# A change to a kernel

A Trainium2 kernel in raw Bass. Each change is traced through the code before it is run; then its result is given, and at the end why.

## The inputs

From the reference program:

~~~python
kernel_name = 'mk_xattn_ffn_d1_seqx_r2_d0a17a'
~~~

The reference program's inputs, by name, type and shape:

~~~text
x: float32 [4, 1024, 1024]
ctx_2048: float32 [4, 1024, 1024]
mask_Bx1xS2_ff0: float32 [4, 1, 1024]
L0_ffn_router_w: float32 [32, 1024]
L0_ffn_e_bias: float32 [32]
L0_ffn_W_gate: float32 [32, 1024, 512]
L0_ffn_W_up: float32 [32, 1024, 512]
L0_ffn_W_down: float32 [32, 512, 1024]
L0_ffn_shared_gate: float32 [1024, 1024]
L0_ffn_shared_up: float32 [1024, 1024]
L0_ffn_shared_down: float32 [1024, 1024]
~~~

## The kernel

This version passes the check below. Parts that the changes do not touch are left out, as marked.

~~~python
from contextlib import ExitStack
import numpy as np
import concourse.bass as bass
from concourse import mybir
ALU = mybir.AluOpType
ACT = mybir.ActivationFunctionType
AX = mybir.AxisListType
F32 = mybir.dt.float32
F16 = mybir.dt.float16
BF16 = mybir.dt.bfloat16
I32 = mybir.dt.int32
U32 = mybir.dt.uint32
P = 128
LN_EPS = 1e-5
FP8_MAX = 448.0
EXPONENT_BITS = 0x7F800000
FP8_MIN_NORMAL = 2.0 ** -6
ROUNDER = 1.5 * 2.0 ** 20
LIFT = 2.0 ** 20
LIFTED_HALF_BIT = 0x00400000
LIFTED_MIN = FP8_MIN_NORMAL * ROUNDER
X_SCALE = 2.0 ** 10
W_SCALE = 2.0 ** 4
H_SCALE = 2.0 ** -2
UP_PROJ = 1.0 / (X_SCALE * W_SCALE)
DOWN_PROJ = 1.0 / (H_SCALE * W_SCALE)
NO_SLOT = 1.0e6
ROUTED_SCALE = 2.5
def moe_kernel(nc, x, ctx_in, mask, router_t, e_bias, w_gate, w_up, w_down, sh_gate, sh_up, sh_down, out,
               xn_dram, slot_dram):
    T, D = x.shape
    E = router_t.shape[1]
    SI = sh_gate.shape[1]
    I = SI // 2
    TOPK, NGRP, TOPG = 4, 8, 3
    EPG = E // NGRP
    C = -(-(5 * T) // (4 * E))
    HC = C // 2
    TC = C - P
    TQ = P // TC
    TD = D // TQ
    G = 256
    NT = G // P
    GROUPS = T // G
    KD = D // P
    KS = SI // P
    KI = I // P
    BATCH_TILES = 8
    HALF = 512
    CH = 4
    XCHUNKS = T // (CH * P)
    CCHUNKS = XCHUNKS - 2
    COLS = 2 * E
    with ExitStack() as stack:
        def sb(name, shape, dt):
            return stack.enter_context(nc.sbuf_tensor(name, shape, dt))
        def sem(name):
            return stack.enter_context(nc.semaphore(name))
        W = sb("W", [P, 49152], F16)
        BIG = sb("BIG", [P, 24576], BF16)
        X = sb("X", [P, 2 * NT * D], F32)
        FR = sb("FR", [P, 4096], F32)
        XT = sb("XT", [P, 2 * KD * G], F16)
        HH = sb("HH", [P, 2 * KS * G], F16)
        SG = sb("SG", [P, 5 * G], F32)
# ... lines 66 to 124 left out
        PS = [stack.enter_context(nc.psum_tensor(f"ps{i}", [P, 512], F32)) for i in range(8)]
        def wview(at, k, n):
            return W[:, at:at + k * n].rearrange("p (k n) -> p k n", k=k)
        SW = [[wview((2 * m + v) * 8192, 8, 1024) for v in range(2)] for m in range(3)]
        EW = [[[wview(b * 24576 + (2 * m + v) * 4096, KI if m == 2 else KD, D if m == 2 else I) for v in range(2)]
               for m in range(3)] for b in range(2)]
        p1_slot = [W[:, s * 8192:(s + 1) * 8192].bitcast(F32) for s in range(6)]
        sw_stage = [W[:, 32768 + 4096 * s:32768 + 4096 * (s + 1)].bitcast(F32) for s in range(4)]
        sd_stage = [BIG[:, 10240 + 2048 * s:10240 + 2048 * (s + 1)].bitcast(F32) for s in range(3)]
        ctx0 = [BIG[:, 8192 + 4096 * m:8192 + 4096 * (m + 1)].bitcast(F32) for m in range(4)]
        ctx_ring = [BIG[:, 16384 + 2048 * s:16384 + 2048 * (s + 1)].bitcast(F32) for s in range(2)]
        M_main = BIG[:, 22528:24576].bitcast(F32)
        lift_x = XT[:, :].bitcast(F32)
        lift_ctx = [HH[:, :].bitcast(F32), W[:, 24576:28672].bitcast(F32)]
        ew_stage = [BIG[:, 4096 * m:4096 * (m + 1)].bitcast(F32) for m in range(6)]
        xbuf = [X[:, b * NT * D:(b + 1) * NT * D].rearrange("p (t d) -> p t d", t=NT) for b in range(2)]
        xn = [FR[:, j * D:(j + 1) * D] for j in range(NT)]
        xqT = FR[:, 2048:3072].bitcast(BF16).rearrange("p (k t) -> p k t", k=KD)
        xq = [FR[:, 3072 + 512 * j:3072 + 512 * (j + 1)].bitcast(BF16) for j in range(NT)]
        xh = [FR[:, 3072 + 512 * j:3072 + 512 * (j + 1)].bitcast(F16) for j in range(NT)]
        xl = [BIG[:, 20480 + D * j:20480 + D * (j + 1)].bitcast(F16) for j in range(NT)]
        xT = [XT[:, v * KD * G:(v + 1) * KD * G].rearrange("p (k t) -> p k t", k=KD) for v in range(2)]
        hT = [HH[:, v * KS * G:(v + 1) * KS * G].rearrange("p (k t) -> p k t", k=KS) for v in range(2)]
        eT = [XT[:, v * KD * G:v * KD * G + KD * C].rearrange("p (k t) -> p k t", k=KD) for v in range(2)]
        ehT = [HH[:, v * KS * G:v * KS * G + KI * C].rearrange("p (k t) -> p k t", k=KI) for v in range(2)]
        sig = [SG[:, b * G:(b + 1) * G] for b in range(2)]
# ... lines 151 to 185 left out
        pool_step = sem("pool_step")
# ... lines 187 to 190 left out
        sw_hi, sw_lo, rw_hi, rw_lo = map(sem, ("sw_hi", "sw_lo", "rw_hi", "rw_lo"))
# ... lines 192 to 196 left out
        d_q, d_cq, d_x2, d_var, d_nb, d_xl, d_t, d_h, d_hl, d_out, d_picks, d_route, d_chain = map(
            sem, ("d_q", "d_cq", "d_x2", "d_var", "d_nb", "d_xl", "d_t", "d_h", "d_hl", "d_out", "d_picks",
                  "d_route", "d_chain"))
# ... lines 200 to 204 left out
        def wait(eng, s, value):
            if isinstance(value, int) and value <= 0:
                return
            eng.wait_ge(s, value)
        def settle(eng):
            eng.wait_ge(consts_ready, 2)
        def carry(engine, col):
            return engine.tensor_tensor(expo[:, col:col + 1], expo[:, 0:1], expo[:, 0:1], ALU.add)
        class Chain:
            def __init__(self, eng, s):
                self.eng, self.s, self.before, self.n = eng, s, 0, 0
            def do(self, ins):
                ins.then_inc(self.s, 1)
                self.n += 1
            def sync(self):
                self.eng.wait_ge(self.s, self.before + self.n)
            def link(self, ins):
                self.do(ins)
                self.sync()
            def close(self):
                self.before, self.n = self.before + self.n, 0
        SW_PIECES = [(m, k, 4, ih) for ih in range(2) for m in range(2) for k in (0, 4)]
        SW_PIECES += [(2, k, 2, nh) for nh in range(2) for k in (0, 2, 4, 6)]
        FIRST_SPLITS = [(4, 5), (6, 7), (), (), (), (8, 9), (10,), (11, 12), (13, 14, 15)]
        sw_dram = [sh_gate, sh_up, sh_down]
        LOADS = [("x", 0), ("b", 0), ("x", 1), ("x", 2), ("b", 1), ("x", 3), ("c", 0), ("x", 4), ("c", 1), ("x", 5),
                 ("c", 2), ("x", 6), ("c", 3), ("x", 7), ("c", 4), ("c", 5), ("b", 2), ("b", 3)]
        PEAKS = [("b", 0), ("x", 0), ("x", 1), ("b", 1), ("x", 2), ("c", 0), ("x", 3), ("c", 1), ("x", 4), ("c", 2),
                 ("x", 5), ("c", 3), ("x", 6), ("c", 4), ("c", 5), ("x", 7), ("b", 2), ("b", 3)]
        RING = [piece for piece in LOADS if piece[0] != "b"]
        RING_PEAKS = [piece for piece in PEAKS if piece[0] != "b"]
        def p1_at(piece):
            return RING.index(piece) % 6
        def p1_loads(piece):
            n = RING.index(piece)
            return sum(q[0] == "c" or q[1] > 1 for q in RING[n % 6:n + 1:6])
        def p1_freed(piece):
            return RING_PEAKS.index(piece) + 1
        def sw_slot(n):
            return (n % 4, sw_stage[n % 4]) if n < 8 else (4 + (n - 8) % 3, sd_stage[(n - 8) % 3])
        def sw_uses(n):
            return n // 4 + 1 if n < 8 else (n - 8) // 3 + 1
        def et_part(view, s):
            return view[:, 4 * s:4 * s + 4, 0:P] if s < 2 else view[:, :, P:C]
        def et_bank(s):
            return (PS[2 + s][:, :] if s < 2 else et_tail).rearrange("p (k t) -> p k t", k=4 if s < 2 else KD)
        def rows(dram, start, count):
            return dram[bass.ds(start, count), :]
        block = stack.enter_context(nc.Block())
        @block.sync
        def _(sp):
            def p1_load(piece):
                kind, c = piece
                n = RING.index(piece)
                if n > 5:
# ... lines 260 to 268 left out
            def c0_load(m):
                sp.dma_start(ctx0[m].rearrange("p (t d) -> p t d", t=2),
                             ctx_in[m * 256:(m + 1) * 256, :].rearrange("(t p) d -> p t d", p=P)).then_inc(ld_c0[m], 16)
            def sw_load(n):
                s, stage = sw_slot(n)
                if n < 8:
                    wait(sp, sw_lo, n - 3)
                elif n < 11:
                    wait(sp, d_cq, n - 6)
                else:
                    wait(sp, sw_lo, n - 2)
                m, k0, k, ih = SW_PIECES[n]
                sp.dma_start(stage.rearrange("p (k i) -> p k i", k=k),
                             sw_dram[m][k0 * P:(k0 + k) * P, ih * 512:(ih + 1) * 512]
                             .rearrange("(k p) i -> p k i", p=P)).then_inc(ld_sw[s], 16)
            def x_load(f, b):
                sp.dma_start(xbuf[b], rows(x, f * G, G).rearrange("(t p) d -> p t d", p=P)).then_inc(ld_x[b], 16)
            def ctx_load(t, slot):
                sp.dma_start(ctx_ring[slot], rows(ctx_in, t * P, P)).then_inc(ld_ctx[slot], 16)
# ... lines 288 to 307 left out
            def xn_stores(f):
                for j in range(NT):
                    wait(sp, a_xn, 2 * f + j + 1)
                    sp.dma_start(rows(xn_dram, f * G + j * P, P), xn[j]).then_inc(st_xn[j], 16)
            def xq_transposes(f):
                for j in range(NT):
                    sp.dma_start_transpose(xqT[:, :, j * P:(j + 1) * P], xq[j]).then_inc(t_xq, 16)
            def xn_stores_and_transposes(f):
                for v, ready in ((0, a_hi), (1, d_lo)):
                    sp.wait_ge(ready, 2 * f)
                    sp.dma_start(rows(xn_dram, f * G + v * P, P), xn[v]).then_inc(st_xn[v], 16)
                    for j in range(NT):
                        sp.dma_start_transpose(xT[v][:, :, j * P:(j + 1) * P], (xh, xl)[v][j]).then_inc(t_xn, 16)
            def group(g, r, front=True, ctx=2):
                first = isinstance(g, int) and g == 0
                if first:
                    sp.wait_ge(d_cq, 8)
                elif front:
                    wait(sp, st_out[1 - r], (g + r) * 16)
                    x_load(g + 1, 1 - r)
                if first:
                    sw_load(11)
                    sp.wait_ge(d_q, 4)
                    xq_transposes(1)
                    for n in range(12, 16):
                        sw_load(n)
                    xn_stores_and_transposes(1)
                if front and not first:
                    sp.wait_ge(d_q, 2 * g + 4)
                elif first:
                    sp.wait_ge(d_cq, 9)
                if ctx == 2:
                    ctx_load(2 * g + 10, 0)
                if front and not first:
                    xq_transposes(g + 1)
                if ctx == 2:
                    wait(sp, d_cq, 2 * g + 10)
                    ctx_load(2 * g + 11, 1)
                if front and not first:
                    xn_stores_and_transposes(g + 1)
                for j in range(NT):
                    wait(sp, d_out, 4 * g + 2 * j + 2)
                    sp.dma_start(rows(out, g * G + j * P, P), xbuf[r][:, j, :]).then_inc(st_out[r], 16)
# ... lines 351 to 358 left out
            def ew_load(e, m):
                src = rows((w_gate, w_up, w_down)[m // 2], (e * 2 + m % 2) * P, P)
                sp.dma_start(ew_stage[m], src).then_inc(ld_ew[m], 16)
# ... lines 362 to 380 left out
        def _(pool):
# ... lines 382 to 405 left out
            gp.tensor_copy(identb[:, :], identf[:, :]).then_inc(consts_ready, 2)
            pool.wait_ge(consts_ready, 2)
            for c in range(TQ):
                ch.link(gp.memset(quarter[c * TC:(c + 1) * TC, :], float(c)))
            for c in range(XCHUNKS):
                for h in range(2):
                    cols = slice(c * CH + 2 * h, c * CH + 2 * h + 2)
                    pool.wait_ge(x_sum, 2 * c + h + 1)
                    gp.tensor_scalar(xmean[:, cols], xsum[:, cols], -1.0 / D, None, ALU.mult).then_inc(x_mean, 1)
                cols = slice(c * CH, (c + 1) * CH)
                pool.wait_ge(x_square, 2 * c + 2)
                ch.link(gp.tensor_scalar(xvar[:, cols], xsq[:, cols], 1.0 / D, LN_EPS, ALU.mult, ALU.add))
                ch.link(gp.tensor_tensor(a1[:, cols], xvar[:, cols], expo[:, 0:CH], ALU.pow))
# ... lines 419 to 421 left out
            carry(gp, 2).then_inc(x_norm, 1)
            pool.wait_ge(amax_ready, 1)
            gp.tensor_tensor(sc1[:, 0:1], sc1[:, 0:1], root[:, :], ALU.pow).then_inc(x_root, 1)
            pool.wait_ge(x_norm, 1)
            def pool_carry(before):
                wait(pool, p_carry, before)
                carry(gp, 2).then_inc(p_carry, 1)
            def add_mask(f, b):
                pool.wait_ge(a_v, 2 * f + 2)
                pool_carry(2 * f - 1)
                row = rows(mask, f >> 2, 1).squeeze(0).partition_broadcast(P)
                gp.dma_start(xbuf[b], row.unsqueeze(1).to_broadcast([P, NT, D]), accum_op=ALU.add).then_inc(p_xm, 16)
            def rstd2(f):
                wait(pool, a_xn, 2 * f)
                for j in range(NT):
                    pool.wait_ge(d_var, 2 * f + j + 1)
                    gp.tensor_tensor(rs2[:, j:j + 1], ve2[:, j:j + 1], expo[:, 0:1], ALU.pow).then_inc(p_rs, 1)
            def fill_slots(g, front):
                pool.wait_ge(d_route, g + 1)
                pool_carry(2 * g + (2 if front else 1))
                for m in range(NT * TOPK):
                    gp.indirect_dma_start(out=slot_dram[:, :],
                                          out_offset=bass.IndirectOffsetOnAxis(ap=dest[:, m:m + 1], axis=0),
                                          in_=payload[:, m, :], in_offset=None,
                                          bounds_check=E * C - 1, oob_is_err=False).then_inc(st_slot, 16)
            add_mask(0, 0)
            rstd2(0)
            pool.wait_ge(st_init, 32)
            def group(g, r, front=True):
                if front:
                    add_mask(g + 1, 1 - r)
                    rstd2(g + 1)
                fill_slots(g, front)
            group(0, 0)
            group(1, 1)
            with pool.Fori(1, 5) as pair:
                group(pair * 2, 0)
                group(pair * 2 + 1, 1)
            for g in range(10, GROUPS):
                group(g, g % 2, front=g < GROUPS - 1)
            pool.wait_ge(ld_tab, 16 * (1 + TQ))
            tail = lambda view: view.rearrange("p (e u) -> p e u", u=2)[:, :, 1]
            main = lambda view: view.rearrange("p (e u) -> p e u", u=2)[:, :, 0]
# ... lines 465 to 475 left out
            SLOT_STEPS = ch.before
            def cols(e):
                return bass.ds(e * 2, 2)
            def gather(e, b, step, carries):
                gp.tensor_copy(gix[:, 2 * b:2 * b + 2], gidx[:, cols(e)]).then_inc(pool_step, 1)
                pool.wait_ge(pool_step, step)
                pool_carry(carries)
                for dst, src, u in ((xg[b], xn_dram, 0), (xgt[b], xn_quarters, 1)):
                    gp.indirect_dma_start(out=dst, out_offset=None, in_=src[:, :],
                                          in_offset=bass.IndirectOffsetOnAxis(ap=gix[:, 2 * b + u:2 * b + u + 1], axis=0),
                                          bounds_check=src.shape[0] - 1, oob_is_err=False).then_inc(ld_xg[b], 16)
            def scatter(e, b, step, carries):
                gp.tensor_copy(six[:, 2 * b:2 * b + 2], sidx[:, cols(e)]).then_inc(pool_step, 1)
                pool.wait_ge(pool_step, step)
                pool.wait_ge(x_y, e * 3 + 3)
                pool_carry(carries)
                for src, dst, u in ((ybuf[b], out, 0), (ytail[b], out_quarters, 1)):
                    gp.indirect_dma_start(out=dst[:, :],
                                          out_offset=bass.IndirectOffsetOnAxis(ap=six[:, 2 * b + u:2 * b + u + 1], axis=0),
                                          in_=src, in_offset=None, bounds_check=(T + C) * (TQ if u else 1) - 1,
                                          oob_is_err=True, compute_op=ALU.add).then_inc(st_y[b], 16)
            for j in range(NT):
                pool.wait_ge(st_xn[j], 16 * GROUPS)
            pool.wait_ge(d_lo, 2 * (GROUPS - 1))
            pool.wait_ge(t_xn, 64 * (GROUPS - 1))
            gather(0, 0, SLOT_STEPS + 1, 2 * GROUPS)
            gather(1, 1, SLOT_STEPS + 2, 2 * GROUPS + 1)
            for b in range(2):
                pool.wait_ge(st_out[b], 16 * GROUPS)
            def expert(e, b, more=True):
                if more:
                    steps, carries = e * 2 + (SLOT_STEPS + 2), e * 4 + (2 * GROUPS + 2)
                    pool.wait_ge(x_xt, e * 3 + 3)
                    pool_carry(carries)
                    gather(e + 2, b, steps + 1, carries + 1)
# ... lines 511 to 530 left out
        def _(act):
            ac = nc.scalar
            def split_hi(n):
                s, stage = sw_slot(n)
                act.wait_ge(ld_sw[s], 16 * sw_uses(n))
                if n == 0:
                    act.wait_ge(p1_done, XCHUNKS + CCHUNKS)
                if n == 8:
                    act.wait_ge(sw_lo, 8)
                m, k0, k, ih = SW_PIECES[n]
                ac.activation(SW[m][0][:, k0:k0 + k, ih * 512:(ih + 1) * 512],
                              stage.rearrange("p (k i) -> p k i", k=k), ACT.Copy, scale=W_SCALE).then_inc(sw_hi, 1)
            act.dma_start(rw_f, router_t.rearrange("(k p) e -> p k e", p=P)).then_inc(ld_small, 16)
            act.dma_start(bias_sb[:, :], e_bias.partition_broadcast(P)).then_inc(ld_small, 16)
            for c in range(XCHUNKS):
# ... lines 546 to 555 left out
                if c == 0:
                    act.wait_ge(ld_small, 32)
                    ac.activation(rw[:, :, 0:E], rw_f, ACT.Copy, scale=W_SCALE).then_inc(rw_hi, 1)
                for t in range(CH):
                    if t % 2 == 0:
# ... lines 561 to 565 left out
            def x_scaled(f, b):
                settle(act)
                act.wait_ge(ld_x[b], 16 * (f // 2 + 1) if isinstance(f, int) else (f - b) * 8 + 16)
                for j in range(NT):
                    settle(act)
# ... lines 571 to 576 left out
                    ac.activation(xn[j], xbuf[b][:, j, :], ACT.Identity, bias=b1[:, bass.ds(n, 1)],
                                  scale=a1[:, bass.ds(n, 1)]).then_inc(a_v, 1)
            def ctx_scaled(view):
                ac.activation(view, view, ACT.Copy, scale=sc1[:, 6:7]).then_inc(a_cv, 1)
            def xq_evac(f):
                wait(act, pe_xa, 4 * f)
                for j in range(NT):
                    act.wait_ge(pe_xq, 2 * f + j + 1)
                    ac.activation(xqT[:, :, j * P:(j + 1) * P],
                                  PS[6 + j][:, :].bitcast(BF16).rearrange("p (k t) -> p k t", k=KD),
                                  ACT.Copy).then_inc(a_xq, 1)
            def ln2(f, b):
                for j in range(NT):
                    act.wait_ge(d_nb, 2 * f + j + 1)
                    ac.activation(xn[j], xbuf[b][:, j, :], ACT.Identity, bias=nb2[:, j:j + 1],
                                  scale=rs2[:, j:j + 1]).then_inc(a_xn, 1)
            def xn_hi(f):
                for j in range(NT):
                    act.wait_ge(a_xn, 2 * f + j + 1)
                    ac.activation(xh[j], xn[j], ACT.Copy, scale=X_SCALE).then_inc(a_hi, 1)
            def xt_hi(f):
                for j in range(NT):
                    for h in range(2):
                        act.wait_ge(pe_xt, 4 * f + 2 * j + h + 1)
                        ac.activation(xT[0][:, 4 * h:4 * h + 4, j * P:(j + 1) * P],
                                      PS[6 + h][:, :].rearrange("p (k t) -> p k t", k=4), ACT.Copy,
                                      scale=X_SCALE).then_inc(a_xh, 1)
            def ctx0_scaled(m):
                if m > 1:
                    act.wait_ge(d_cq, 2 * m - 2)
                ctx_scaled(ctx0[m])
                act.wait_ge(a_cv, m + 1)
                ac.activation(lift_ctx[m % 2], ctx0[m], ACT.Copy, scale=LIFT).then_inc(a_lift, 1)
            act.wait_ge(st_init, 32)
            act.wait_ge(scales_ready, 1)
            x_scaled(0, 0)
            for j in range(NT):
                act.wait_ge(a_v, j + 1)
                ac.activation(lift_x[:, j * D:(j + 1) * D], xn[j], ACT.Copy, scale=LIFT).then_inc(a_lift, 1)
            act.wait_ge(scales_ready, 2)
            ctx0_scaled(0)
            ctx0_scaled(1)
            xq_evac(0)
            ctx0_scaled(2)
            ctx0_scaled(3)
            for n in range(4):
                split_hi(n)
            ln2(0, 0)
            xt_hi(0)
            def ring_scaled(slot, count):
                act.wait_ge(ld_ctx[slot], count)
                ctx_scaled(ctx_ring[slot])
            def group(g, r, front=True, ctx=2, weights=None):
                first = isinstance(g, int) and g == 0
                for ic in range(KS):
                    if first:
                        for n in FIRST_SPLITS[ic]:
                            split_hi(n)
                    act.wait_ge(pe_gu, 8 * g + ic + 1)
                    wait(act, d_t, 8 * g + (ic - 1 if ic > 1 else 0))
                    ac.activation(sig[ic % 2], PS[ic % 2][:, 0:G], ACT.Sigmoid, scale=UP_PROJ).then_inc(a_sig, 1)
                    act.wait_ge(d_h, 8 * g + ic + 1)
                    if ic == 0:
                        wait(act, pe_dn, 4 * g)
                    ac.activation(hT[0][:, ic, :], h32[ic % 2], ACT.Copy).then_inc(a_hh, 1)
                    if ic == 0:
                        act.wait_ge(pe_lg, g + 1)
                        ac.activation(lg[:, :], logit_ps, ACT.Copy, scale=UP_PROJ).then_inc(a_lg, 1)
                    if ic == 1:
                        act.wait_ge(pe_lt, g + 1)
                        wait(act, d_route, g)
                        ac.activation(s_sb[:, :, :], score_ps.rearrange("p (t e) -> p t e", t=NT),
                                      ACT.Sigmoid).then_inc(a_sc, 1)
                        if front:
                            x_scaled(g + 1, 1 - r)
                    if ctx and ic == 3:
                        ring_scaled(1, 16 * g + 16)
                    if first and ic == 5:
                        ring_scaled(0, 16)
                if ctx == 2 and not first:
                    ring_scaled(0, 16 * g + 32)
                if weights:
                    weights()
                if first:
                    for n in FIRST_SPLITS[KS]:
                        split_hi(n)
                if front:
                    ln2(g + 1, 1 - r)
                    xn_hi(g + 1)
                if first:
                    ring_scaled(0, 32)
# ... lines 668 to 689 left out
            def et_hi(e):
                for s in range(3):
                    act.wait_ge(x_xt, e * 3 + (s + 1))
                    ac.activation(et_part(eT[0], s), et_bank(s), ACT.Copy, scale=X_SCALE).then_inc(x_xh, 1)
# ... lines 694 to 700 left out
            def rows_out(e, b, u):
                settle(act)
                if u == 0:
                    wait(act, st_y[b], (e - b) * 16)
                act.wait_ge(x_dn, e * 3 + (u + 1))
                dst = ybuf[b][:, u * HALF:(u + 1) * HALF] if u < 2 else ytail[b]
                ac.activation(dst, PS[4 + u][:, :] if u < 2 else dn_tail, ACT.Copy,
                              scale=wts[:, bass.ds(e * 3 + u, 1)]).then_inc(x_y, 1)
# ... lines 709 to 736 left out
        def _(dve):
# ... lines 738 to 740 left out
            def abs_max(view, col):
                ins = ve.tensor_reduce(amax[:, col:col + 1], view, AX.X, ALU.max, apply_absolute_value=True)
                return ins
            def x_peak(c):
                slot = p1_slot[p1_at(("x", c))]
                for h in range(2):
                    dve.wait_ge(x_square, 2 * c + h + 1)
                    ins = ve.tensor_reduce(xpeak[:, c * CH + 2 * h:c * CH + 2 * h + 2],
                                           slot[:, 2 * h * D:2 * (h + 1) * D].rearrange("p (t d) -> p t d", t=2), AX.X, ALU.max)
                ins.then_inc(p1_done, 1)
            def ctx_peak(piece):
                kind, c = piece
                if kind == "b":
                    dve.wait_ge(ld_c0[c], 16)
                    ch.do(abs_max(ctx0[c], CCHUNKS + c))
                else:
                    dve.wait_ge(ld_p1[p1_at(piece)], 16 * p1_loads(piece))
                    abs_max(p1_slot[p1_at(piece)], c).then_inc(p1_done, 1)
            def peak_spread_row(n):
                dve.wait_ge(peak_across, n + 1)
                ch.link(ve.tensor_reduce(sc1[0:1, 12 + n:13 + n], peak_in[n], AX.X, ALU.max))
                ve.tensor_copy(peak_row, sc1[0:1, 12 + n:13 + n].to_broadcast([1, P])).then_inc(peak_spread, 1)
            def fp8_scale(n):
                at = 4 * n
                dve.wait_ge(peak_back, n + 1)
                ch.link(ve.tensor_scalar(sc1[:, at + 1:at + 2], peak_out[n], 1e-12, None, ALU.max))
                ch.link(ve.reciprocal(sc1[:, at + 3:at + 4], sc1[:, at + 1:at + 2]))
                ch.link(ve.tensor_scalar(sc1[:, at + 2:at + 3], sc1[:, at + 3:at + 4], FP8_MAX, None, ALU.mult))
                ch.link(ve.reciprocal(sc1[:, at + 3:at + 4], sc1[:, at + 2:at + 3]))
            def fp8_round(v, scratch, dst):
                ch.link(ve.tensor_scalar(scratch.bitcast(I32), v.bitcast(I32), EXPONENT_BITS, None, ALU.bitwise_and))
                ch.link(ve.tensor_scalar(scratch, scratch, FP8_MIN_NORMAL, ROUNDER, ALU.max, ALU.mult))
                ch.link(ve.tensor_tensor(v, v, scratch, ALU.add))
                return ve.tensor_tensor(dst, scratch, v, ALU.subtract)
            def fp8_round_lifted(v, lifted, dst):
                ch.link(ve.tensor_scalar(lifted.bitcast(I32), lifted.bitcast(I32), EXPONENT_BITS, LIFTED_HALF_BIT,
                                         ALU.bitwise_and, ALU.bitwise_or))
                ch.link(ve.scalar_tensor_tensor(out=v, in0=lifted, scalar=LIFTED_MIN, in1=v, op0=ALU.max, op1=ALU.add))
                return ve.scalar_tensor_tensor(out=dst, in0=lifted, scalar=LIFTED_MIN, in1=v, op0=ALU.max,
                                               op1=ALU.subtract)
            def x_round(f, j, scratch):
                dve.wait_ge(a_v, 2 * f + j + 1)
                if isinstance(f, int) and f == 1:
                    dve.wait_ge(pe_xq, 2)
                else:
                    dve.wait_ge(t_xn, 64 * f - 64)
                wait(dve, d_q, 2 * f + j)
                fp8_round(xn[j], scratch, xq[j]).then_inc(d_q, 1)
# ... lines 789 to 813 left out
            def x0_round(j):
                dve.wait_ge(a_lift, j + 1)
                fp8_round_lifted(xn[j], lift_x[:, j * D:(j + 1) * D], xq[j]).then_inc(d_q, 1)
            def ctx0_round(m, tiles=2):
                dve.wait_ge(a_lift, 3 + m)
                for t in range(0, 2, tiles):
                    cols = slice(t * D, (t + tiles) * D)
                    fp8_round_lifted(ctx0[m][:, cols], lift_ctx[m % 2][:, cols],
                                     BIG[:, (2 * m + t) * D:(2 * m + t + tiles) * D]).then_inc(d_cq, tiles)
# ... lines 823 to 826 left out
            for m in range(4):
                ctx0_round(m, tiles=1 if m == 3 else 2)
            def split_lo(n):
                s, stage = sw_slot(n)
                m, k0, k, ih = SW_PIECES[n]
                dve.wait_ge(sw_hi, n + 1)
                cut = (slice(None), slice(k0, k0 + k), slice(ih * 512, (ih + 1) * 512))
                ve.scalar_tensor_tensor(out=SW[m][1][cut], in0=stage.rearrange("p (k i) -> p k i", k=k),
                                        scalar=W_SCALE, in1=SW[m][0][cut], op0=ALU.mult,
                                        op1=ALU.subtract).then_inc(sw_lo, 1)
            def add_cross(f, b, j):
                dve.wait_ge(p_xm, 16 * f + 16)
                for h in range(2):
                    at = xbuf[b][:, j, h * HALF:(h + 1) * HALF]
                    dve.wait_ge(pe_xa, 4 * f + 2 * j + h + 1)
                    bank = PS[4 + h] if j and isinstance(f, int) and f == 0 else PS[2 + h]
                    ve.scalar_tensor_tensor(out=at, in0=bank[:, :], scalar=sc1[:, 9:10], in1=at,
                                            op0=ALU.mult, op1=ALU.add).then_inc(d_x2, 1)
            def ln2_stats(f, b, j):
                dve.wait_ge(d_x2, 4 * f + 2 * j + 2)
                for h in range(2):
                    ch.do(ve.bn_stats(st2[:, j, h, :], xbuf[b][:, j, h * HALF:(h + 1) * HALF]))
                ch.sync()
                carry(ve, 1)
                ch.link(ve.bn_aggr(mv2[:, j, :], st2[:, j, :, :]))
                ve.tensor_scalar(ve2[:, j:j + 1], mv2[:, j, 1:2], LN_EPS, None, ALU.add).then_inc(d_var, 1)
            def shift(f, j):
                dve.wait_ge(p_rs, 2 * f + j + 1)
                ve.scalar_tensor_tensor(out=nb2[:, j:j + 1], in0=mv2[:, j, 0:1], scalar=-1.0, in1=rs2[:, j:j + 1],
                                        op0=ALU.mult, op1=ALU.mult).then_inc(d_nb, 1)
            def xn_lo(f, j):
                dve.wait_ge(a_hi, 2 * f + (j - 1))
                ve.scalar_tensor_tensor(out=xl[j], in0=xn[j], scalar=X_SCALE, in1=xh[j], op0=ALU.mult,
                                        op1=ALU.subtract).then_inc(d_lo, 1)
            def residual(f, b):
                for j in range(NT):
                    add_cross(f, b, j)
                    ln2_stats(f, b, j)
            def xt_lo(f, j):
                for h in range(2):
                    dve.wait_ge(a_xh, 4 * f + 2 * j + h + 1)
                    ve.scalar_tensor_tensor(out=xT[1][:, 4 * h:4 * h + 4, j * P:(j + 1) * P],
                                            in0=PS[6 + h][:, :].rearrange("p (k t) -> p k t", k=4), scalar=X_SCALE,
                                            in1=xT[0][:, 4 * h:4 * h + 4, j * P:(j + 1) * P],
                                            op0=ALU.mult, op1=ALU.subtract).then_inc(d_xl, 1)
            add_cross(0, 0, 0)
            ln2_stats(0, 0, 0)
            add_cross(0, 0, 1)
            shift(0, 0)
            ln2_stats(0, 0, 1)
            shift(0, 1)
            split_lo(0)
            split_lo(1)
            xt_lo(0, 0)
            xt_lo(0, 1)
            for n in range(2, 4):
                split_lo(n)
            def route_groups(g):
                dve.wait_ge(a_sc, g + 1)
                ch.link(ve.tensor_tensor(sc[:, :, :], s_sb[:, :, :], bias_sb[:, :].unsqueeze(1).to_broadcast([P, NT, E]),
                                         ALU.add))
                q = sc[:, :, :].rearrange("p t (g i) -> p (t g) i", i=EPG)
                ch.do(ve.tensor_tensor(g_a[:, :], q[:, :, 0], q[:, :, 1], ALU.max))
                ch.do(ve.tensor_tensor(g_b[:, :], q[:, :, 2], q[:, :, 3], ALU.max))
                ch.do(ve.tensor_tensor(g_c[:, :], q[:, :, 0], q[:, :, 1], ALU.add))
                ch.do(ve.tensor_tensor(g_d[:, :], q[:, :, 2], q[:, :, 3], ALU.add))
                ch.sync()
                ch.do(ve.tensor_tensor(g_a[:, :], g_a[:, :], g_b[:, :], ALU.add))
                ch.do(ve.tensor_tensor(g_c[:, :], g_c[:, :], g_d[:, :], ALU.max))
                ch.sync()
                ch.do(ve.tensor_tensor(g_a[:, :], g_a[:, :], g_c[:, :], ALU.max))
                ga = g_a[:, :].rearrange("p (t g) -> p t g", t=NT)
                ch.sync()
                carry(ve, 1)
                for j in range(NT):
                    ch.do(ve.max(g_top[:, j, :], ga[:, j, :]))
                ch.sync()
                carry(ve, 1)
                for j in range(NT):
                    ch.do(ve.max_index(g_idx[:, j, :], g_top[:, j, :], ga[:, j, :]))
                ch.sync()
# ... lines 908 to 928 left out
            def route_picks():
                ch.link(ve.tensor_copy(e_idf[:, :, :], e_idx[:, :, 0:TOPK]))
                ch.link(ve.tensor_tensor(e_eq[:, :, :, :],
                                         iota_e[:, :].unsqueeze(1).unsqueeze(1).to_broadcast([P, NT, TOPK, E]),
                                         e_idf[:, :, :].unsqueeze(3).to_broadcast([P, NT, TOPK, E]), ALU.is_equal))
                with nc.allow_low_precision(reason="zeros and ones"):
                    ve.tensor_reduce(picks[:, :, :], e_eq[:, :, :, :].rearrange("p t k e -> p t e k"), AX.X,
                                     ALU.add).then_inc(d_picks, 1)
            def route_weights():
                ch.link(ve.tensor_tensor(e_pr[:, :, :, :], e_eq[:, :, :, :],
                                         s_sb[:, :, :].unsqueeze(2).to_broadcast([P, NT, TOPK, E]), ALU.mult))
                ch.link(ve.tensor_reduce(r_w[:, :, :], e_pr[:, :, :, :], AX.X, ALU.add))
                ch.link(ve.tensor_reduce(r_den[:, :], r_w[:, :, :], AX.X, ALU.add))
                ch.link(ve.tensor_scalar(r_den[:, :], r_den[:, :], 1e-20, None, ALU.add))
                ch.link(ve.reciprocal(r_den[:, :], r_den[:, :]))
                ch.link(ve.tensor_tensor(r_w[:, :, :], r_w[:, :, :], r_den[:, :].unsqueeze(2).to_broadcast([P, NT, TOPK]),
                                         ALU.mult))
            def read_positions(g):
                dve.wait_ge(pe_pos, g + 1)
                ve.tensor_tensor(e_pr[:, :, :, :], e_eq[:, :, :, :],
                                 pos_ps.unsqueeze(2).to_broadcast([P, NT, TOPK, E]), ALU.mult).then_inc(d_pos, 1)
# ... lines 950 to 969 left out
            def add_shared(g, r, u):
                j, h = u // 2, u % 2
                at = xbuf[r][:, j, h * HALF:(h + 1) * HALF]
                dve.wait_ge(pe_dn, 4 * g + u + 1)
                ve.scalar_tensor_tensor(out=at, in0=PS[4 + u % 2][:, :], scalar=DOWN_PROJ, in1=at, op0=ALU.mult,
                                        op1=ALU.add).then_inc(d_out, 1)
            def ctx_round(g, t, slot, tiles):
                dve.wait_ge(a_cv, tiles - 4)
                wait(dve, pe_xa, 4 * g + 4)
                fp8_round(ctx_ring[slot], M_main, BIG[:, bass.ds((t & 15) * D, D)]).then_inc(d_cq, 1)
# ... lines 980 to 1050 left out
            STEPS = GROUP_STEPS
# ... lines 1052 to 1061 left out
            def ew_lo(e, b, m):
                dve.wait_ge(x_hi, e * 6 + (m + 1))
                stage = ew_stage[m]
                k = 4 if m < 4 else 2
                src = stage.rearrange("p (k i) -> p k i", k=k)
                cut = (slice(None), slice((m % 2) * k, (m % 2) * k + k), slice(None))
                hi, lo = EW[b][m // 2]
                ve.scalar_tensor_tensor(out=lo[cut], in0=src, scalar=W_SCALE, in1=hi[cut], op0=ALU.mult,
                                        op1=ALU.subtract).then_inc(x_lo, 1)
            def et_lo(e):
                for s in range(3):
                    dve.wait_ge(x_xh, e * 3 + (s + 1))
                    ve.scalar_tensor_tensor(out=et_part(eT[1], s), in0=et_bank(s), scalar=X_SCALE,
                                            in1=et_part(eT[0], s), op0=ALU.mult, op1=ALU.subtract).then_inc(x_xl, 1)
# ... lines 1076 to 1108 left out
        def _(pe):
            te = nc.tensor
            def product(out_ps, weights, data, chunks, cols, pieces=None):
                (whi, wlo), (xhi, xlo) = weights, data
                steps = [(a, b, k) for k in range(chunks) for a, b in ((whi, xhi), (whi, xlo), (wlo, xhi))]
                for n, (a, b, k) in enumerate(steps):
                    if pieces is not None and n in (0, len(steps) // 2):
                        pe.wait_ge(sw_lo, pieces + 1 + (n > 0))
                    ins = te.matmul(out_ps, a[:, k, cols], b[:, k, :], start=n == 0, stop=n == len(steps) - 1)
                return ins
            def down(out_ps, acts, weights, chunks, toks, cols, last_chunk=None):
                (hhi, hlo), (whi, wlo) = acts, weights
                steps = [(a, b, k) for k in range(chunks) for a, b in ((hhi, whi), (hhi, wlo), (hlo, whi))]
                for n, (a, b, k) in enumerate(steps):
                    if last_chunk and n == 3 * (chunks - 1):
                        pe.wait_ge(*last_chunk)
                    ins = te.matmul(out_ps, a[:, k, toks], b[:, k, cols], start=n == 0, stop=n == len(steps) - 1)
                return ins
            def xq_transpose(f):
                wait(pe, d_xl, 4 * f)
                for j in range(NT):
                    pe.wait_ge(d_q, 2 * f + j + 1)
                    bank = PS[6 + j][:, :].bitcast(BF16)
                    for k in range(KD):
                        ins = te.transpose(bank[:, k * P:(k + 1) * P], xq[j][:, k * P:(k + 1) * P], identb[:, :])
                    ins.then_inc(pe_xq, 1)
            def cross(f):
# ... lines 1136 to 1140 left out
                for j in range(NT):
                    for h in range(2):
                        if j:
                            pe.wait_ge(d_x2, 4 * f + h + 1)
                        for k in range(KD):
                            ctx_at = (batch & 1) * (8 * D) + (k * D + h * HALF)
# ... lines 1147 to 1149 left out
            def cross_first():
                pe.wait_ge(a_xq, 2)
                for k in range(KD):
                    if k % 2 == 0 or k == KD - 1:
                        pe.wait_ge(d_cq, k + 2 if k < KD - 2 else k + 1)
                    for j in range(NT):
                        for h in range(2):
                            ins = te.matmul(PS[2 + 2 * j + h][:, :], xqT[:, k, j * P:(j + 1) * P],
                                            BIG[:, k * D + h * HALF:k * D + (h + 1) * HALF],
                                            start=k == 0, stop=k == KD - 1)
                            if k == KD - 1:
                                ins.then_inc(pe_xa, 1)
            def xt_transpose(f, j):
                pe.wait_ge(a_xn, 2 * f + j + 1)
                for h in range(2):
                    if j == 0:
                        pe.wait_ge(a_xq, 2 * f + h + 1)
                    else:
                        pe.wait_ge(d_xl, 4 * f + h + 1)
                    for k in range(4):
                        ins = te.transpose(PS[6 + h][:, k * P:(k + 1) * P], xn[j][:, (4 * h + k) * P:(4 * h + k + 1) * P],
                                           identf[:, :])
                    ins.then_inc(pe_xt, 1)
            def group(g, r, front=True):
                if isinstance(g, int) and g == 0:
                    pe.wait_ge(d_xl, 4)
                else:
                    pe.wait_ge(t_xn, 64 * g)
                for ic in range(KS):
                    first = isinstance(g, int) and g == 0 and ic % 4 == 0
                    wait(pe, d_h, 8 * g + (ic - 1 if ic > 1 else 0))
                    cols = slice(ic * P, (ic + 1) * P)
                    product(PS[ic % 2][:, 0:G], SW[0], xT, KD, cols, ic if first else None)
                    product(PS[ic % 2][:, G:2 * G], SW[1], xT, KD, cols, ic + 2 if first else None).then_inc(pe_gu, 1)
                    if ic == 0:
                        pe.wait_ge(d_x2, 4 * g + 4)
                        for k in range(KD):
                            for v in range(2):
                                ins = te.matmul(logit_ps[2 * E * v:2 * E * (v + 1), :], rw[:, k, :], xT[v][:, k, :],
                                                start=k == 0, stop=k == KD - 1)
                        ins.then_inc(pe_lg, 1)
                    if ic == 1:
                        pe.wait_ge(a_lg, g + 1)
                        for j in range(NT):
                            ins = te.matmul(score_ps[:, j * E:(j + 1) * E], lg[:, j * P:(j + 1) * P], sel[:, :],
                                            start=True, stop=True)
                        ins.then_inc(pe_lt, 1)
                    if ic == (KS - 1 if front else 3):
                        pe.wait_ge(d_picks, g + 1)
                        wait(pe, d_out, 4 * g)
                        wait(pe, d_route, g)
                        te.matmul(pos_ps[:, 0, :], tri[:, :], picks[:, 0, :], start=True, stop=False)
                        te.matmul(pos_ps[:, 0, :], ones[:, :], cumb[:, :], start=False, stop=True)
                        te.matmul(pos_ps[:, 1, :], tri[:, :], picks[:, 1, :], start=True, stop=False)
                        te.matmul(pos_ps[:, 1, :], ones[:, :], picks[:, 0, :], start=False, stop=False)
                        te.matmul(pos_ps[:, 1, :], ones[:, :], cumb[:, :], start=False, stop=True).then_inc(pe_pos, 1)
                if front:
                    cross(g + 1)
                pe.wait_ge(d_hl, 8 * g + 7)
                for u in range(4):
                    j, h = u // 2, u % 2
                    wait(pe, d_out, 4 * g + (u - 1 if u > 1 else 0))
                    if u == 1:
                        pe.wait_ge(d_pos, g + 1)
                    if isinstance(g, int) and g == 0 and u < 2:
                        pe.wait_ge(sw_lo, 12 + 4 * u)
                    down(PS[4 + u % 2][:, :], hT, SW[2], KS, slice(j * P, (j + 1) * P),
                         slice(h * HALF, (h + 1) * HALF),
                         last_chunk=(d_hl, 8 * g + 8) if u == 0 else None).then_inc(pe_dn, 1)
            pe.wait_ge(consts_ready, 2)
            for n, ready in ((0, x_root), (1, amax_ready)):
                pe.wait_ge(ready, n + 1)
                te.transpose(peak_in[n], sc1[:, 4 * n:4 * n + 1], identf[:, :]).then_inc(peak_across, 1)
                pe.wait_ge(peak_spread, n + 1)
                te.transpose(peak_out[n], peak_row, identf[0:1, 0:1]).then_inc(peak_back, 1)
            xq_transpose(0)
            cross_first()
# ... lines 1227 to 1236 left out
            def et_transpose(e, b):
                pe.wait_ge(ld_xg[b], (e - b) * 16 + 32)
                for s in range(2):
                    for k in range(4):
                        ins = te.transpose(PS[2 + s][:, k * P:(k + 1) * P], xg[b][:, (4 * s + k) * P:(4 * s + k + 1) * P],
                                           identf[:, :])
                    ins.then_inc(x_xt, 1)
                quarters = et_tail.rearrange("p (c q t) -> p q c t", c=TQ, q=2)
                for q in range(2):
                    ins = te.transpose(quarters[:, q], xgt[b][:, q * P:(q + 1) * P], identf[:, :])
                ins.then_inc(x_xt, 1)
# ... lines 1248 to 1289 left out
GROUP_STEPS = 57
def kernel(**inputs):
# ... lines 1292 to 1294 left out
    T, D = 4096, 1024
    def pieces(w):
        e, rows, cols = w.shape
        return w.reshape(e, 2, rows // 256, 128, cols).transpose(0, 1, 3, 2, 4).reshape(e * 256, rows // 256 * cols)
# ... lines 1299 to 1313 left out
    for name, v in data.items():
        v = np.ascontiguousarray(v)
        arrays[f"in_{name}"] = v
        args.append(nc.dram_tensor(f"in_{name}", v.shape, mybir.dt.from_np(v.dtype), kind="ExternalInput").ap())
    args.append(nc.dram_tensor("out_rows", (T + 160, D), F32, kind="ExternalOutput").ap())
    args.append(nc.dram_tensor("xn_rows", (T, D), F32).ap())
    args.append(nc.dram_tensor("slots", (32 * 160, 2), F32).ap())
# ... lines 1321 to 1324 left out
~~~

## The check

Each version is built for the chip and then run in the instruction-level simulator with its race detector on. The run must end, and the outputs must be finite and agree with the reference within bounds. A version can fail by a data race, a semaphore race, a deadlock, NaN or inf, wrong values, a read of memory that it has not written, or a refusal by the build. The simulator fills memory that was never written with NaN and refuses most reads of bytes that still belong to an earlier tile.

## Change 1, to the kernel above

~~~diff
--- before.py
+++ after.py
@@ -226,6 +226,7 @@
         SW_PIECES = [(m, k, 4, ih) for ih in range(2) for m in range(2) for k in (0, 4)]
         SW_PIECES += [(2, k, 2, nh) for nh in range(2) for k in (0, 2, 4, 6)]
         FIRST_SPLITS = [(4, 5), (6, 7), (), (), (), (8, 9), (10,), (11, 12), (13, 14, 15)]
+        POOL_SPLITS = 3
         sw_dram = [sh_gate, sh_up, sh_down]
         LOADS = [("x", 0), ("b", 0), ("x", 1), ("x", 2), ("b", 1), ("x", 3), ("c", 0), ("x", 4), ("c", 1), ("x", 5),
                  ("c", 2), ("x", 6), ("c", 3), ("x", 7), ("c", 4), ("c", 5), ("b", 2), ("b", 3)]
@@ -244,6 +245,8 @@
             return (n % 4, sw_stage[n % 4]) if n < 8 else (4 + (n - 8) % 3, sd_stage[(n - 8) % 3])
         def sw_uses(n):
             return n // 4 + 1 if n < 8 else (n - 8) // 3 + 1
+        def xt_bank(j, h):
+            return PS[(2 if j else 6) + h][:, :]
         def et_part(view, s):
             return view[:, 4 * s:4 * s + 4, 0:P] if s < 2 else view[:, :, P:C]
         def et_bank(s):
@@ -445,6 +448,15 @@
                                           in_=payload[:, m, :], in_offset=None,
                                           bounds_check=E * C - 1, oob_is_err=False).then_inc(st_slot, 16)
             add_mask(0, 0)
+            ch.close()
+            for n in range(POOL_SPLITS):
+                stage = sw_slot(n)[1]
+                m, k0, k, ih = SW_PIECES[n]
+                cut = (slice(None), slice(k0, k0 + k), slice(ih * 512, (ih + 1) * 512))
+                pool.wait_ge(sw_hi, n + 1)
+                ch.link(gp.tensor_scalar(stage, stage, W_SCALE, None, ALU.mult))
+                gp.tensor_tensor(SW[m][1][cut], stage.rearrange("p (k i) -> p k i", k=k), SW[m][0][cut],
+                                 ALU.subtract).then_inc(sw_lo, 1)
             rstd2(0)
             pool.wait_ge(st_init, 32)
             def group(g, r, front=True):
@@ -599,7 +611,7 @@
                     for h in range(2):
                         act.wait_ge(pe_xt, 4 * f + 2 * j + h + 1)
                         ac.activation(xT[0][:, 4 * h:4 * h + 4, j * P:(j + 1) * P],
-                                      PS[6 + h][:, :].rearrange("p (k t) -> p k t", k=4), ACT.Copy,
+                                      xt_bank(j, h).rearrange("p (k t) -> p k t", k=4), ACT.Copy,
                                       scale=X_SCALE).then_inc(a_xh, 1)
             def ctx0_scaled(m):
                 if m > 1:
@@ -616,11 +628,13 @@
             act.wait_ge(scales_ready, 2)
             ctx0_scaled(0)
             ctx0_scaled(1)
+            split_hi(0)
             xq_evac(0)
             ctx0_scaled(2)
+            split_hi(1)
             ctx0_scaled(3)
-            for n in range(4):
-                split_hi(n)
+            split_hi(2)
+            split_hi(3)
             ln2(0, 0)
             xt_hi(0)
             def ring_scaled(slot, count):
@@ -866,7 +880,7 @@
                 for h in range(2):
                     dve.wait_ge(a_xh, 4 * f + 2 * j + h + 1)
                     ve.scalar_tensor_tensor(out=xT[1][:, 4 * h:4 * h + 4, j * P:(j + 1) * P],
-                                            in0=PS[6 + h][:, :].rearrange("p (k t) -> p k t", k=4), scalar=X_SCALE,
+                                            in0=xt_bank(j, h).rearrange("p (k t) -> p k t", k=4), scalar=X_SCALE,
                                             in1=xT[0][:, 4 * h:4 * h + 4, j * P:(j + 1) * P],
                                             op0=ALU.mult, op1=ALU.subtract).then_inc(d_xl, 1)
             add_cross(0, 0, 0)
@@ -875,11 +889,9 @@
             shift(0, 0)
             ln2_stats(0, 0, 1)
             shift(0, 1)
-            split_lo(0)
-            split_lo(1)
             xt_lo(0, 0)
             xt_lo(0, 1)
-            for n in range(2, 4):
+            for n in range(POOL_SPLITS, 4):
                 split_lo(n)
             def route_groups(g):
                 dve.wait_ge(a_sc, g + 1)
@@ -1165,21 +1177,27 @@
                     if j == 0:
                         pe.wait_ge(a_xq, 2 * f + h + 1)
                     else:
-                        pe.wait_ge(d_xl, 4 * f + h + 1)
+                        pe.wait_ge(d_x2, h + 1)
                     for k in range(4):
-                        ins = te.transpose(PS[6 + h][:, k * P:(k + 1) * P], xn[j][:, (4 * h + k) * P:(4 * h + k + 1) * P],
+                        ins = te.transpose(xt_bank(j, h)[:, k * P:(k + 1) * P], xn[j][:, (4 * h + k) * P:(4 * h + k + 1) * P],
                                            identf[:, :])
                     ins.then_inc(pe_xt, 1)
             def group(g, r, front=True):
                 if isinstance(g, int) and g == 0:
-                    pe.wait_ge(d_xl, 4)
+                    for j in range(NT):
+                        pe.wait_ge(d_xl, 2 * j + 2)
+                        toks = slice(j * P, (j + 1) * P)
+                        for ic in range(2):
+                            product(PS[ic][:, toks], SW[0], [view[:, :, toks] for view in xT], KD,
+                                    slice(ic * P, (ic + 1) * P), 0 if j == 0 and ic == 0 else None)
                 else:
                     pe.wait_ge(t_xn, 64 * g)
                 for ic in range(KS):
                     first = isinstance(g, int) and g == 0 and ic % 4 == 0
                     wait(pe, d_h, 8 * g + (ic - 1 if ic > 1 else 0))
                     cols = slice(ic * P, (ic + 1) * P)
-                    product(PS[ic % 2][:, 0:G], SW[0], xT, KD, cols, ic if first else None)
+                    if not (isinstance(g, int) and g == 0 and ic < 2):
+                        product(PS[ic % 2][:, 0:G], SW[0], xT, KD, cols, ic if first else None)
                     product(PS[ic % 2][:, G:2 * G], SW[1], xT, KD, cols, ic + 2 if first else None).then_inc(pe_gu, 1)
                     if ic == 0:
                         pe.wait_ge(d_x2, 4 * g + 4)
~~~

### Trace

1. Hunks in order.
 - `POOL_SPLITS = 3` is a new constant.
 - `xt_bank(j, h)` gives PS[6+h] for j=0 and PS[2+h] for j=1.
 - Pool: after `add_mask(0, 0)`, three splits run. They touch `sw_stage[0..2]`, `SW[m][1]`, `sw_hi`, `sw_lo` and the `ch` semaphore.
 - ACT: `xt_hi` reads `xt_bank`. `split_hi(0)` moves before `xq_evac(0)`, `split_hi(1)` before `ctx0_scaled(3)`, and 2 and 3 follow it.
 - DVE: `xt_lo` reads `xt_bank`. `split_lo(0..2)` are removed and 3 remains.
 - PE: the j=1 transposes go to PS[2], PS[3] and wait on `d_x2` instead of `d_xl`.
 - PE: group 0 computes the gate products for ic 0 and 1 in token halves, waiting `d_xl` 2 and then 4. The ordinary gate product is skipped for ic < 2.

2. Pool chain counts. `ch.close()` moves `n` into `before`, and `sync` waits `before + n`, so the sum is unchanged. Links of n=0, 1, 2 wait before+1, +2, +3. `SLOT_STEPS = ch.before` is taken later from the same object, so the later steps shift with it. Lines 465 to 475 are left out, but nothing printed hard-codes this count.

3. Operands on Pool. `stage` is SBUF fp32 with 4*512 = 2048 columns. `SW[m][1][cut]` and `SW[m][0][cut]` are SBUF fp16 of [P, 4, 512]. GPSIMD touches no PSUM here. The tensor_scalar result is followed by a wait before its reader. ACT reads the unscaled stage in `split_hi(n)`, and Pool overwrites it only after `pool.wait_ge(sw_hi, n + 1)`. That line closes the question about the in-place scaling.

4. ACT early splits. Does `split_hi(0)` overwrite a live phase-1 slot? It waits `p1_done` at XCHUNKS + CCHUNKS = 8 + 6 = 14, which is every ring peak. Its output is in `SW[0][0]`, W columns 0 to 8191. n=1 writes the same view with k 4 to 7. n=2 and 3 write `SW[1][0]`, columns 16384 to 24575. `lift_ctx[1]` is W[24576:28672], so none of the hi parts meets it.

5. The lo parts. `SW[m][1]` begins at (2m+1)*8192. For n=0 and n=1, m=0, so columns 8192 to 16383 are written, clear of `lift_ctx`. For n=2, `SW_PIECES[2]` is (1, 0, 4, 0), so the output is `SW[1][1][:, 0:4, 0:512]`. That view starts at 3*8192 = 24576 with rows of 1024. The writes are columns 24576-25087, 25600-26111, 26624-27135 and 27648-28159, all inside `lift_ctx[1]` = W[24576:28672].

6. Who still uses `lift_ctx[1]`? `ctx0_scaled(3)` on ACT writes it (3 % 2 = 1) and makes `a_lift` 6. DVE `ctx0_round(3)` waits `a_lift` 3 + 3 = 6. Through `fp8_round_lifted`, for each of two tiles, it rewrites `lifted` in place, reads it with v, then reads it again for the final subtraction. Only then does `d_cq` reach 7 and 8. In the version before, `split_lo(2)` ran on DVE after `ctx0_round(3)` and much later waits such as `pe_xa`, so DVE itself supplied the order.

7. Does anything order the Pool write after those DVE accesses?
 - Pool waits for n=2: `sw_hi` 3, then its own link.
 - `sw_hi` 3 is incremented by `split_hi(2)`. Its waits are `ld_sw[2]` at 16 only, since the extra waits belong to n=0 and n=8.
 - Preceding ACT work: `ctx0_scaled(3)` waits `d_cq` 2*3-2 = 4, which covers rounds 0 and 1 and not round 3. It then waits for its own `a_cv`.
 - `xq_evac(0)` waits `pe_xq` up to 2, which comes from the x rounding `d_q`.
 - The SP load of piece 2 has `wait(sp, sw_lo, n - 3)` = -1, which is no wait. Its stage was freed by phase-1 peaks, before any context rounding.
 - Pool's earlier `add_mask(0, 0)` waits `a_v` 2. `rstd2(0)`, whose `d_var` wait would follow the cross work, is placed after the splits.
 No path from `d_cq` 7 or 8, nor from `pe_xa`, reaches the Pool write.

8. Could engine timing rescue it? ACT produces the lift for round 3 and goes straight to `split_hi(2)`. DVE has six operations of 1024 columns for round 3, perhaps with earlier rounds queued. Pool may be behind with pieces 0 and 1. The distance varies, but the engines are ordered only by semaphores, as the Trainium skill's architecture overview says of unsynchronised access to one memory. The two accesses are therefore unordered on every schedule. A late Pool write merely happens to be harmless in values.

9. Mixed increments of `sw_lo`. Pool gives 1, 2, 3 and DVE `split_lo(3)` gives 4. Can DVE count first? `split_lo(3)` follows `shift(0, 0)`, which waits `p_rs` 1 from `rstd2(0)`, issued on Pool after piece 2. The GPSIMD page says core k begins the next instruction after its own share, and completion needs all eight cores. So `p_rs` completion implies that every core finished its split shares. Whether the checker credits that for the un-waited `sw_lo` 3 increment is not settled by printed lines. It would be met later than step 7's overlap.

10. PE banks. `cross_first` fills PS[2+2j+h]. The j=1 transposes into PS[2+h] wait `d_x2` h+1, and `add_cross(0, 0, 0)` reads PS[2] and PS[3] to give exactly 1 and 2. `add_cross(0, 0, 1)` reads PS[4+h]. Readers `xt_hi` and `xt_lo` both use `xt_bank`. `cross` is partly left out, but PE has passed `d_xl` 4 by then.

11. Split gate products. PS[0][:, 0:128] closes its accumulation before PS[0][:, 128:256] opens. The PSUM page says `first_mm` clears bits and not data, so the finished half stays. The j=1 half and the up product at 256:512 are each whole groups. The first product waits `sw_lo` 1 and 2, covering `SW[0]` columns 0 to 511, enough for ic 0 and 1.

12. Deadlock. Pool's splits need `sw_hi` 3. ACT needs `d_cq` 4 and `pe_xq` 2, neither of which depends on `p_rs`. ACT's `ln2` comes after `split_hi(3)`, so no cycle arises.

13. Weighing. The certain fault is Pool piece 2 writing `SW[1][1]` over `lift_ctx[1]` with nothing behind `ctx0_round(3)`. The `sw_lo` producer mix is a lesser and later doubt. The forecast is a data race in SBUF between Pool and DVE, reported before any output comparison.

Verdict before the run: it fails with a data race (chance of passing: 5 in 100).

### Result

The version failed with a data race.

~~~text
RaceCondition: Single-core race (core 0)
WRITE(W) without proper synchronization with prior op READ(W) which is DVE instruction #64, but this WRITE is only synchronized with DVE instructions through #58.
Prior Instruction I-2773 : DVE TensorScalarPtr wait:S[d_chain]>=29 out=[dt.bfloat16@BIG_set+6144:[[24576, 128], [1, 1024]]] in=[dt.float32@W_set+12288:[[24576, 128], [1, 1024]], 24576, dt.float32@BIG_set+10240:[[12288, 128], [1, 1024]]] op0=AluOpType.max reverse0=False op1=AluOpType.subtract reverse1=False apply_transpose=False is_tensor_scalar_addr=False is_scalar_tensor_tensor=True is_tensor_tensor_scan=False negate_second_output=False  update:S[d_cq]++1
Current Instruction I-626 :  PL TensorTensor wait:S[pool_step]>=58 out=[dt.float16@W_set+24576:[[49152, 128], [1024, 4], [1, 512]]] in=[dt.float32@W_set+20480:[[24576, 128], [1, 2048]], dt.float16@W_set+16384:[[49152, 128], [1024, 4], [1, 512]]] op=AluOpType.subtract  update:S[sw_lo]++1
~~~

## Trying a fix

Steps 5 to 7 found this: Pool I-626 writes `SW[1][1]` at W 24576 while DVE #64, I-2773, reads fp32 W+12288, the same bytes, in `ctx0_round(3)`; Pool is ordered only through #58. Piece 2 needs `d_cq` 8. Step 9's mixed `sw_lo` order, formerly DVE's own, is made explicit too.

~~~diff
--- before.py
+++ after.py
@@ -455,4 +455,6 @@
                 cut = (slice(None), slice(k0, k0 + k), slice(ih * 512, (ih + 1) * 512))
                 pool.wait_ge(sw_hi, n + 1)
+                if n == 2:
+                    pool.wait_ge(d_cq, 8)
                 ch.link(gp.tensor_scalar(stage, stage, W_SCALE, None, ALU.mult))
                 gp.tensor_tensor(SW[m][1][cut], stage.rearrange("p (k i) -> p k i", k=k), SW[m][0][cut],
@@ -892,4 +894,5 @@
             xt_lo(0, 0)
             xt_lo(0, 1)
+            dve.wait_ge(sw_lo, POOL_SPLITS)
             for n in range(POOL_SPLITS, 4):
                 split_lo(n)
~~~

`d_cq` reaches 8 only after the second tile of `ctx0_round(3)`, so every access to `lift_ctx[1]` precedes piece 2. That round needs nothing from Pool's splits, so no cycle arises. The DVE wait for `sw_lo` 3 puts its increment 4 after Pool's three, and they need only `sw_hi` 3 and `d_cq` 8. The remaining risk is a second fault in the PSUM bank changes or left-out lines. Chance of passing: 83 in 100.

The patched version passed the check.

The pass confirms that the wait for `d_cq` 8 orders piece 2 behind round 3, which cures the fault; the patched version was not run on a chip. It stands before the in-place scaling too, which does not touch `lift_ctx[1]`, so that overlap with round 3 is given up; it could stand between the two Pool instructions. The `sw_lo` wait was not tested alone, so its need is not proven.

## Why change 1 failed

The deciding rule is in the code and the message: no semaphore path joins the two accesses. The Trainium skill's architecture overview calls such unsynchronised access a real hazard.

In the first kernel `split_lo(2)` stood on DVE behind `add_cross`. Its `pe_xa` wait follows `cross_first`, which waits for `d_cq` 8.

On a chip an early Pool write would corrupt the lifted context before it is rounded (not run).

The trace in hindsight. The forecast was right. Step 5 found the overlap and step 7 decided it by listing Pool's waits against `d_cq` 7 and 8; both hold. The message confirms piece 2, round 3 and the direction, a Pool write after a DVE read. On step 9's doubt about `sw_lo`: the patched version makes DVE wait for Pool's three increments before it adds the fourth, and an increment ordered after the counted ones is safe. The pass leaves the moved banks, the token halves and the absence of a deadlock in steps 10 to 12 without objection in the simulator. Step 10 partly rested on the left-out `cross`.

To carry over. When a write moves to another engine's queue, list every view that aliases its destination. For each one, find what orders its earlier reads and writes before the moved write, which across engines is a semaphore path, because the old queue's position and waits no longer supply it.
